# A change to a kernel

A Trainium2 kernel in raw Bass for eight cores. Each change is traced through the code before it is run; then its result is given, and at the end why.

## The inputs

The reference program's inputs, by name, type and shape, before any split over the cores:

~~~text
L0_attn_x: float32 [8, 2048, 2048]
L0_attn_Wi: float32 [128, 2048]
L0_attn_Wo: float32 [2048, 128]
L0_attn_A_log: float32 [128, 16]
L0_attn_Wb: float32 [16, 128]
L0_attn_Wc: float32 [16, 128]
L0_attn_Wdt: float32 [128, 128]
L0_attn_b_dt: float32 [128]
L0_attn_Wg: float32 [128, 2048]
L0_ffn_w_norm: float32 [2048]
L0_ffn_w_gv: float32 [16384, 2048]
L0_ffn_w_out: float32 [2048, 8192]
~~~

## The kernel

This version passes the check below. Parts that the changes do not touch are left out, as marked.

~~~python
import contextlib
import numpy as np
import concourse.bass as bass
import concourse.mybir as mybir
from concourse.bass_utils import run_bass_kernel_spmd
F32 = mybir.dt.float32
BF16 = mybir.dt.bfloat16
FP8 = mybir.dt.float8e4
FP16 = mybir.dt.float16
ALU = mybir.AluOpType
AF = mybir.ActivationFunctionType
AX = mybir.AxisListType
S = 2048
D = 2048
NSC = 128
KST = 16
H = 8192
TS = 512
NTS = S // TS
DC = D // 128
HC = H // 128
NT = S // 128
HALF = S // 2
# ... lines 24 to 30 stand in the diff
        self.n = 0
        self.items = []
        self.seen = {}
    def wait(self, *tokens):
        for tok in tokens:
            if tok is None:
                continue
            h, v = tok
            if self.seen.get(id(h), 0) >= v:
                continue
            self.seen[id(h)] = v
            self.items.append((None, h, v))
    def do(self, fn, count=True):
        if count:
            self.n += 1
        self.items.append((fn, self.h if count else None, 1))
        return (self.h, self.n)
    def dma(self, slot, fn):
        slot.n += 16
        self.items.append((fn, slot.h, 16))
        return (slot.h, slot.n)
# ... lines 52 to 63 left out
def build_program():
    nc = bass.Bass("TRN2", target_bir_lowering=False)
    st = contextlib.ExitStack()
    def din(name, shape):
        return nc.dram_tensor(name, shape, F32, kind="ExternalInput").ap()
    xq = din("xq", [NTS, 4, 128, 4 * TS])
    xn = din("xn", [NT, 128, D])
# ... lines 71 to 73 left out
    wbT = din("wbT", [NSC, KST])
    wcT = din("wcT", [NSC, KST])
    woT = din("woT", [NSC, D])
    alog = din("alog", [NSC, KST])
    bdt = din("bdt", [NSC, 1])
    wnrep = din("wnrep", [128, D])
    wgvt = din("wgvt", [HC, 2, 128, DC * 128])
    woutT = din("woutT", [HC, 128, D])
    out = nc.dram_tensor("out", [NT, 128, D], F32, kind="ExternalOutput").ap()
# ... lines 83 to 89 stand in the diff
    po = Queue(st, nc, "sPOOL")
    sp = Queue(st, nc, "sSP")
    def slot(name):
        return Slot(st, nc, name)
    def sb(stack, name, shape, dt, side="left"):
        return stack.enter_context(nc.sbuf_tensor(name, shape, dt, side=side))
    def ps(stack, name, shape, dt=F32):
        return stack.enter_context(nc.psum_tensor(name, shape, dt))
    onesf = sb(st, "onesf", [128, 128], F32)
    identf = sb(st, "identf", [128, 128], F32)
    identb = sb(st, "identb", [128, 128], BF16)
    magn = sb(st, "magn", [128, 1], F32)
    magp = sb(st, "magp", [128, 1], F32)
# ... lines 103 to 105 left out
    accg = sb(st, "accg", [128, 2 * HC], F32)
    acco = sb(st, "acco", [128, 2 * HC], F32)
    red2 = sb(st, "red2", [128, 2], F32)
    wsc = sb(st, "wsc", [128, 8], F32)
    st1 = sb(st, "st1", [128, 16 * NT], F32)
    hcl = sb(st, "hcl", [128, NT], F32)
    c1c = sb(st, "c1c", [128, NT], F32)
    c2c = sb(st, "c2c", [128, NT], F32)
    SUM, SSQ, MU, MU2, VAR, SD, RS, V1, V2, SD2, RI, GM, HM, RH, SR, SUMB = range(16)
    def col(kind, i, n=1):
# ... lines 116 to 127 stand in the diff
    rcount = [-NFRONT % RING]
    def ring_load(src):
        s = rcount[0] % RING
        rcount[0] += 1
        ap = rap[s]
        sp.wait(*rfree[s])
        tok = sp.dma(rslot[s], lambda e: e.dma_start(out=ap, in_=src))
        rfree[s] = []
        return s, ap, tok
    one = [slot(f"ld{i}") for i in range(4)]
# ... lines 138 to 145 left out
    wbc_b = sb(sB, "wbc_b", [NSC, 2 * KST], BF16, "right")
    alog_s = sb(sB, "alog_s", [NSC, KST], F32, "right")
    carry = sb(sB, "carry", [NSC, KST], F32, "right")
# ... lines 149 to 151 left out
    w_s = sb(sB, "w_s", [NSC, 2 * TS], F32, "right")
    sp2 = sb(sB, "sp2", [NSC, TS], F32, "right")
    ak = sb(sB, "ak", [NSC, 3 * TS], F32, "right")
    uk = sb(sB, "uk", [NSC, 2 * TS], F32, "right")
    stk = sb(sB, "stk", [NSC, 2 * TS], F32, "right")
# ... lines 157 to 163 stand in the diff
    wnb = sb(sA, "wnb", [128, D], F32)
    pA = contextlib.ExitStack()
    pz = ps(pA, "pz", [NSC, TS])
    pg = ps(pA, "pg", [NSC, TS])
    pb = ps(pA, "pb", [NSC, TS])
    pc = ps(pA, "pc", [NSC, TS])
    py = ps(pA, "py", [NSC, TS])
    pwo = ps(pA, "pwo", [128, 2 * TS])
    ptr = ps(pA, "ptr", [128, D // 2], BF16)
    xslot = [slot(f"xn{i}") for i in range(NX)]
    def chain(*fns):
        for f in fns:
            t = dv.do(f)
            dv.wait(t)
        return t
    t_small = None
    for ap, src in ((wdt_f[:], wdtT), (wbc_f[:, 0:KST], wbT), (wbc_f[:, KST:2 * KST], wcT),
                    (alog_s[:], alog), (bdt_s[:], bdt)):
# ... lines 182 to 184 left out
    po.wait(t_one)
# ... lines 186 to 188 left out
    po.wait(t_idf)
    t_idb = po.do(lambda e: e.tensor_copy(out=identb[:], in_=identf[:]))
    t_magp = dv.do(lambda e: e.memset(magp[:], MAGIC))
# ... lines 192 to 194 left out
    def cast_in(src, out, eng=dv):
        s, ap, tok = ring_load(src)
        eng.wait(tok)
# ... lines 198 to 204 left out
    def abs_act(n=1):
        for _ in range(n):
            i = g_next[0]
            if i >= len(g_tiles) - 2:
                return
            g_next[0] += 1
            s, ap, tok = ring_load(wgvt[g_tiles[i]])
            ac.wait(tok)
            t_absa[0] = ac.do(lambda e, ap=ap, i=i: e.activation(out=ap, in_=ap, func=AF.Abs,
                                                     accum_out=accg[:, i:i + 1]))
            rfree[s].append(t_absa[0])
    def abs_dve(n=1, keep=False):
        for _ in range(n):
# ... lines 218 to 221 left out
            s, ap, tok = ring_load(wgvt[g_tiles[i]])
            dv.wait(tok)
# ... lines 224 to 229 left out
    t_cast, t_zg, t_zb, t_gs, t_dtm, t_dt, t_w, t_sp = {}, {}, {}, {}, {}, {}, {}, {}
# ... lines 231 to 236 left out
    def zg_mm(q, c):
        pe.wait(t_cast[(q, c)], t_wib, t_wgb)
        if c == 0:
            pe.wait(t_w.get(q - 1), t_dt.get(q - 1))
# ... lines 241 to 246 left out
    def zg_out(q):
        ac.wait(t_zg[q], t_pcl.get(q - 2))
        t_zb[q] = ac.do(lambda e: e.copy(out=half(zbf, q), in_=pz[:]))
        ac.wait(t_ybf.get(q - 2))
# ... lines 251 to 253 left out
    def softplus(q):
        d = half(dt_s, q)
        ac.wait(t_dtm[q], t_small, t_akl.get(q - 2))
        ac.do(lambda e: e.activation(out=d, in_=pg[:], func=AF.Relu, bias=bdt_s[:]))
        ac.wait(t_dt.get(q - 1))
# ... lines 259 to 267 left out
    def dt_w(q):
# ... lines 269 to 271 left out
        dv.wait(t_dt[q], t_uk.get(16 * q - 17))
        t_w[q] = dv.do(lambda e: e.tensor_mul(out=half(w_s, q), in0=d, in1=pz[:]))
    NSTEP = 4 * KST
    t_ak, t_uk, t_st, t_p, t_pb, t_pc, t_y = {}, {}, {}, {}, {}, {}, {}
# ... lines 276 to 278 left out
    def emit_ak(t):
        q, k = divmod(t, KST)
        po.wait(t_na[0], t_dt[q], t_st.get(t - 3))
# ... lines 282 to 286 left out
    def emit_bc(t, dst, c, kept, after):
        q, k = divmod(t, KST)
        pe.wait(t_wbc, t_zb[q], after)
# ... lines 290 to 294 left out
    def emit_uk(t):
        q = t // KST
        dv.wait(t_pb[t], t_w[q])
        t_uk[t] = dv.do(lambda e: e.tensor_mul(out=half(uk, t), in0=half(w_s, q), in1=pb[:]))
    def scan_dve(t):
        q, k = divmod(t, KST)
        dv.wait(t_ak[t], t_uk[t], t_cy.get(t - KST), t_car)
# ... lines 302 to 306 left out
        dv.wait(t_st[t], t_pc[t], t_y.get(t - 2))
# ... lines 308 to 310 left out
    def scan_pe(t):
        q, k = divmod(t, KST)
        if t + 2 < NSTEP:
            emit_bc(t + 2, pb, 0, t_pb, t_uk[t + 1])
        if t + 1 < NSTEP:
            emit_bc(t + 1, pc, KST, t_pc, t_p[t])
        pe.wait(t_p[t], t_idf)
        if k == 0:
            pe.wait(t_ybf.get(q - 1))
        t_y[t] = pe.do(lambda e: e.matmul(py[:], identf[:], half(pk, t), start=(k == 0),
                                          stop=(k == KST - 1)))
    def y_out(q):
        dv.wait(t_y[16 * q + 15], t_gs[q], t_ysp.get(q - 1))
# ... lines 324 to 329 stand in the diff
    t_rt, t_stat, t_scl = {}, {}, {}
    t_xn, t_s1, t_sq, t_g, t_gm, t_t, t_qb, t_tr, t_ev, t_wol = {}, {}, {}, {}, {}, {}, {}, {}, {}, {}
    def rs(i):
        return res[:, (i % NX) * D:(i % NX + 1) * D]
    def qbi(i):
        return qb[:, (i % 2) * D:(i % 2 + 1) * D]
    def xload(i):
        if i < NT:
            ac.wait(t_qb.get(i - NX))
            t_xn[i] = ac.dma(xslot[i % NX], lambda e: e.dma_start(out=rs(i), in_=xn[i]))
    def wo_mm(i, h):
        q = i // 4
        pe.wait(t_ybf[q], t_wob, t_s1.get((i, 0) if h else (i - 1, 1)))
        for c in range(2):
            t_wol[(i, h)] = pe.do(lambda e, c=c: e.matmul(
                pwo[:, c * TS:(c + 1) * TS], half(ybf, q)[:, (i % 4) * 128:(i % 4 + 1) * 128],
                wo_s[:, (2 * h + c) * TS:(2 * h + c + 1) * TS], start=True, stop=True),
                count=(c == 1))
        if i % 4 == 3 and h == 1:
            t_wol[q] = t_wol[(i, h)]
    def add_res(i, h):
        r = rs(i)[:, h * 1024:(h + 1) * 1024]
        dv.wait(t_wol[(i, h)], t_xn[i])
        t_s1[(i, h)] = dv.do(lambda e: e.scalar_tensor_tensor(
            out=r, in0=pwo[:], scalar=1.0, in1=r, op0=ALU.mult, op1=ALU.add,
            accum_out=col(SUMB if h else SUM, i)))
    def square(i):
        ac.wait(t_s1[(i, 0)], t_s1[(i, 1)], t_sq.get(i - 1))
        t_sq[i] = ac.do(lambda e: e.activation(out=sqj[:], in_=rs(i), func=AF.Square,
                                               accum_out=col(SSQ, i)))
    def root(i0, k, dst, src):
        c = lambda kind: col(kind, i0, 2)
        ac.wait(t_stat[(i0, k)], t_eps)
        t_rt[(i0, k)] = ac.do(lambda e: e.activation(out=c(dst), in_=c(src), func=AF.Sqrt,
                                                     bias=epsc[:]))
# ... lines 365 to 402 left out
    def round_act(i):
        ac.wait(t_t[i], t_mag, t_tr.get((i - 2, 1)))
        t_qb[i] = ac.do(lambda e: e.activation(out=qbi(i), in_=rs(i), func=AF.Identity,
                                               bias=magn[:]))
    def trans(i, h):
        pe.wait(t_qb[i], t_idb, t_ev.get((i, 0) if h else (i - 1, 1)))
# ... lines 409 to 510 left out
    po.wait(t_wob)
# ... lines 512 to 523 left out
    for t in range(NSTEP + 16 + 6):
        q, k = divmod(t, KST)
        if t < NSTEP:
            scan_dve(t)
            scan_pe(t)
            if q + 1 < 4:
# ... lines 530 to 533 left out
                elif k == 10:
                    zg_out(q + 1)
                elif k == 11:
                    softplus(q + 1)
                elif k == 13:
# ... lines 539 to 546 stand in the diff
                y_out(q)
                wo_mm(4 * q, 0)
        elif t >= NSTEP + 8:
            abs_dve(1)
        if t == NSTEP + 3:
            dv.wait(t_ak[NSTEP - 1], t_y[NSTEP - 1], t_pc[NSTEP - 1], t_ysp[3], (dv.h, dv.n))
            sB.close()
            Ta = sb(sQ, "Ta", [128, 3 * 8 * TS], FP16, "right")
            Bop = [bops(0, Ta), None]
            tsum = bsums(0, Ta)
# ... lines 557 to 559 left out
    dv.wait(t_ev[(NT - 1, 1)], t_qb[NT - 1], t_s1[(NT - 1, 1)], t_wol[3])
    sA.close()
    Tb = sb(sQ, "Tb", [128, 3 * 8 * TS], FP16, "right")
    sA = contextlib.ExitStack()
    dg = sb(sA, "dg", [128, 2 * TS], F32)
# ... lines 565 to 567 left out
    for b in range(NTS):
# ... lines 569 to 577 left out
        pe.wait(t, t_one, t_c1[b - 2] if b >= 2 else t_uk[NSTEP - 1], t_p[NSTEP - 1])
# ... lines 579 to 590 left out
    pe.wait(t, t_one, t_s1[(NT - 1, 1)])
# ... lines 592 to 597 left out
    t_mq = chain(lambda e: e.tensor_scalar_mul(out=wsc[:, 2:3], in0=wsc[:, 0:1], scalar1=1.0 / QB),
                 lambda e: e.tensor_scalar(out=c1c[:], in0=hcl[:], scalar1=wsc[:, 2:3],
                                           scalar2=None, op0=ALU.mult))
    t_pend = [t_ev[(NT - 1, 1)], t_mq, (pe.h, pe.n), (ac.h, ac.n), t_ysp[3]]
    pA.close()
    sA.close()
    sR.close()
    sF = contextlib.ExitStack()
    Mx = sb(sF, "Mx", [128, S], F32)
    NW = 3
    wop = sb(sF, "wop", [128, NW * 7 * 1024], FP8)
    wa21 = sb(sF, "wa21", [128, 1024], FP8)
    sn = sb(sF, "sn", [128, 4 * TS], F32)
# ... lines 611 to 618 stand in the diff
    oslot = [slot(f"qs{i}") for i in range(NO)]
    hslot = [slot(f"half{i}") for i in range(NHALF)]
    hfree = [[] for _ in range(NHALF)]
    hcount = [4]
    def half_load(src):
        s = hcount[0] % NHALF
        hcount[0] += 1
        ap = ring[:, s * 1024:(s + 1) * 1024]
        sp.wait(*hfree[s])
        tok = sp.dma(hslot[s], lambda e: e.dma_start(out=ap, in_=src))
        hfree[s] = []
        return s, ap, tok
# ... lines 631 to 633 left out
    GATE, VAL = 1, 0
# ... lines 635 to 644 left out
    def tern_half(jp, h, i, src=None, eng=None):
        s, ap, tok = src or half_load(wsrc(jp, h, i))
        eng = eng or po
        eng.wait(tok, t_mq)
# ... lines 649 to 651 left out
        ac.wait(t, t_as.get("A21") if i == 2 else None, before(jp, h))
        t_A[(jp, h, i)] = ac.do(lambda e: e.activation(out=out, in_=ap, func=AF.Sign,
                                                       bias=magn[:], saturate=False))
        hfree[s].append(t_A[(jp, h, i)])
    t_as = {}
    def wsums(jp, h):
        A = lambda n: aop(jp, h, n)
        def tt(o, x, y, op):
            t_as[(jp, h, o)] = dv.do(lambda e: e.tensor_tensor(out=A(o), in0=x, in1=y, op=op,
                                                                    saturate=False))
            return t_as[(jp, h, o)]
# ... lines 663 to 667 left out
        t = tt("S2", A("S1"), A("A11"), ALU.subtract)
        dv.wait(t)
        tt("S4", A("A12"), A("S2"), ALU.subtract)
    o_abs, t_qo, t_os = {}, {}, {}
    def osrc(i):
        return woutT[i // 2][:, (i % 2) * 1024:(i % 2 + 1) * 1024]
    def abs_half(i):
        s, ap, tok = half_load(osrc(i))
        ac.wait(tok)
# ... lines 677 to 699 stand in the diff
        t = dv.do(lambda e: e.tensor_reduce(out=red2[:, 1:2], in_=acco[:], axis=AX.X, op=ALU.add))
        pe.wait(t)
        t = pe.do(lambda e: e.matmul(bank[:, 0:1], onesf[:], red2[:, 1:2], start=True, stop=True))
        dv.wait(t)
        t_so[0] = chain(lambda e: e.tensor_scalar(
            out=wsc[:, 3:4], in0=bank[:, 0:1], scalar1=1.0 / (H * D), scalar2=EPS,
            op0=ALU.mult, op1=ALU.max))
        t_rd_o[0] = t_so[0]
        t_so[0] = chain(lambda e: e.reciprocal(out=wsc[:, 4:5], in_=wsc[:, 3:4]),
# ... lines 709 to 712 left out
    CH = (("P1", PA, "A11", "B11", True), ("P7", PD, "S3", "T3", True),
# ... lines 714 to 717 left out
    t_pr, t_sn, t_x, t_y, t_e, t_u, t_us, t_ua, t_mxx = {}, {}, {}, {}, {}, {}, {}, {}, {}
# ... lines 719 to 721 left out
    def products(n, xs):
        jp, tp, h = n // 4, (n // 2) % 2, 1 - n % 2
        for x in xs:
            name, b, a, t2, first = CH[x]
            if b == PA:
                pe.wait({"P1": t_y.get(n - 2), "P6": t_sn.get((n, "p1")),
                         "P5": t_sn.get((n, "u2"))}[name])
                if name == "P1":
                    pe.wait(t_sn.get((n - 2, "u4")), t_rd_o[0])
            elif b == PD:
                pe.wait(t_red.get(0) if n == NSET - 1 else None)
                pe.wait(t_x.get(n - 2) if first else t_sn[(n, "p7")])
            else:
                pe.wait((t_x if b == PB else t_y).get(n - 2))
            pe.wait(t_A[(jp, h, A_TOK[a])] if a in A_TOK else t_as[(jp, h, a)])
            pe.wait(t_T[(tp, int(t2[1]))] if t2[0] == "T" else None)
            w, m, o = aop(jp, h, a), Bop[tp][t2], bank(h, b)
            for k in range(8):
                t_pr[(n, name)] = pe.do(lambda e, k=k, w=w, m=m, o=o, first=first: e.matmul(
                    o, w[:, k * 128:(k + 1) * 128], m[:, k * TS:(k + 1) * TS],
                    start=(first and k == 0), stop=(k == 7), skip_group_check=not first),
                    count=(k == 7))
            if n == 4 * (HC // 4) - 1 and x == 2:
                mean_o(bank(GATE, PC))
        if tp == 1 and xs[-1] == 6:
            t_setend[(jp, h)] = t_pr[(n, "P5")]
    SN = {"p1": (0, "P1", PA), "u2": (1, "P6", PA), "u4": (2, "P5", PA), "p7": (3, "P7", PD)}
    def snap(n, name):
        h = 1 - n % 2
        i, prod, b = SN[name]
        ac.wait(t_pr[(n, prod)], (t_x if i < 2 else t_y).get(n - 1))
# ... lines 753 to 760 left out
    def combine(n, v):
        h, p, snv, sgv, uv, m, q = parts(n, v)
        o = sgv if h == GATE else uv
        if v == 0:
            dv.wait(t_pr[(n, "P2")], t_pr[(n, "P4")], t_sn[(n, "p1")], t_sn[(n, "u2")])
        else:
            dv.wait(t_pr[(n, "P3")], t_pr[(n, "P5")], t_sn[(n, "p7")], t_sn[(n, "u4")])
        dv.wait(t_mxx.get((n - 1, v)) if h == GATE else t_us.get(m - NU))
# ... lines 769 to 786 left out
    def through(n, v):
# ... lines 788 to 791 left out
        else:
            jp = n // 4
            ac.wait(t_u[m])
            t_us[m] = ac.dma(uslot[m % NU], lambda e: e.dma_start(
                out=u_sp[4 * q:4 * q + 4, jp].rearrange("t p w -> p t w"),
                in_=uv.rearrange("p (t w) -> p t w", t=4)))
            t_ua[m] = ac.do(lambda e: e.activation(out=sgv, in_=uv, func=AF.Abs))
    def largest(n, v):
        h, p, snv, sgv, uv, m, q = parts(n, v)
        o = Mx[:, q * TS:(q + 1) * TS].rearrange("p (t w) -> p t w", t=4)
        a = sgv.rearrange("p (t j w) -> p j t w", j=2, t=4)
        dv.wait(t_ua[m], t_mx0, t_mxx.get((n - 4, v)))
# ... lines 804 to 821 stand in the diff
        pe.wait(*(t_mxx[(n, v)] for n in (NSET - 3 + 2 * g,) for v in (0, 1)),
                t_x[NSET - 3 + 2 * g], t_y[NSET - 3 + 2 * g])
        for i in range(8):
            t_tr2[g] = pe.do(lambda e, i=i: e.transpose(
                bank2(h, 0)[:, i * 128:(i + 1) * 128],
                Mx[:, (8 * g + i) * 128:(8 * g + i + 1) * 128], identf[:]), count=(i == 7))
        dv.wait(t_tr2[g])
        t_red[g] = dv.do(lambda e: e.tensor_reduce(
            out=hcl[:, 8 * g:8 * g + 8].rearrange("p (t w) -> p t w", w=1),
            in_=bank2(h, 0).rearrange("p (t w) -> p t w", t=8), axis=AX.X, op=ALU.max))
# ... lines 832 to 834 left out
    def stage_scales(g):
        s = slice(8 * g, 8 * g + 8)
        c = lambda kind: col(kind, 8 * g, 8)
        dv.wait(t_red[g])
        t_sc[g] = chain(
            lambda e: e.tensor_mul(out=c2c[:, s], in0=hcl[:, s], in1=c1c[:, s]),
            lambda e: e.tensor_scalar_max(out=c2c[:, s], in0=c2c[:, s], scalar1=EPS),
            lambda e: e.reciprocal(out=hcl[:, s], in_=c2c[:, s]),
            lambda e: e.scalar_tensor_tensor(out=hcl[:, s], in0=hcl[:, s], scalar=QB,
                                             in1=c1c[:, s], op0=ALU.mult, op1=ALU.mult),
            lambda e: e.tensor_scalar(out=c2c[:, s], in0=c2c[:, s], scalar1=wsc[:, 5:6],
                                      scalar2=None, op0=ALU.mult),
            lambda e: e.tensor_scalar_mul(out=c(V1), in0=c(RS), scalar1=2.0),
            lambda e: e.scalar_tensor_tensor(out=c(V2), in0=c(MU), scalar=-1.0, in1=c(V1),
                                             op0=ALU.mult, op1=ALU.mult),
# ... lines 850 to 860 stand in the diff
            pe.wait(t_dgs[(g, k)], t_red[g], t_x[NSET - 2 + g], t_y[NSET - 2 + g])
            o = bank2(h, 2 - 2 * k)
# ... lines 863 to 869 stand in the diff
                    out=s2b[:, 2 * g * TS:2 * (g + 1) * TS], in_=o))
            else:
# ... lines 872 to 966 stand in the diff
                  dv if i % 2 == 0 else po)
    wsums(0, GATE)
    NSET = 2 * HC
    n_o = [0, 0]
    def job(n, i):
        jp, s = divmod(n, 4)
        if s in (0, 2) or jp == HC // 2 - 1:
            if jp < HC // 4:
# ... lines 975 to 981 left out
    for n in range(NSET):
# ... lines 983 to 1013 left out
        snap(n, "u2")
        if n == 0:
            tern_half(0, VAL, 3)
            t_mx0 = po.do(lambda e: e.memset(Mx[:], 0.0))
            wsums(0, VAL)
        if n == 0:
            job(n, 0)
        job(n, 1)
        job(n, 2)
        job(n, 3)
# ... lines 1024 to 1095 stand in the diff
    blk = st.enter_context(nc.Block())
    blk.tensor(pe.emit)
    blk.vector(dv.emit)
    blk.scalar(ac.emit)
    blk.gpsimd(po.emit)
    blk.sync(sp.emit)
# ... lines 1102 to 1133 left out
~~~

## The check

Each version is built for the chip and then run in the instruction-level simulator with its race detector on. The run must end, and the outputs must be finite and agree with the reference within bounds. A version can fail by a data race, a semaphore race, a deadlock, NaN or inf, wrong values, a read of memory that it has not written, or a refusal by the build. The simulator fills memory that was never written with NaN and refuses most reads of bytes that still belong to an earlier tile.

## Change 1, to the kernel above

~~~diff
--- before.py
+++ after.py
@@ -24,7 +24,7 @@
 EPS = 1e-5
 QB = 127.0
 MAGIC = 12582912.0
-RING = 5
+RING = 4
 class Queue:
     def __init__(self, stack, nc, name):
         self.h = stack.enter_context(nc.semaphore(name))
@@ -83,7 +83,8 @@
     u_sp = nc.dram_tensor("u_sp", [NT, HC // 2, 128, 256], F32, kind="Internal").ap()
     y_sp = nc.dram_tensor("y_sp", [NSC, S], F32, kind="Internal").ap()
     wo_sp = nc.dram_tensor("wo_sp", [NSC, D], BF16, kind="Internal").ap()
-    qo_sp = nc.dram_tensor("qo_sp", [HC, 128, D // 2], BF16, kind="Internal").ap()
+    wq_sp = nc.dram_tensor("wq_sp", [2, 4, 128, 8 * 7 * 256], BF16, kind="Internal").ap()
+    r_sp = nc.dram_tensor("r_sp", [NT, 128, D // 2], F32, kind="Internal").ap()
     pe = Queue(st, nc, "sPE")
     dv = Queue(st, nc, "sDVE")
     ac = Queue(st, nc, "sACT")
@@ -116,12 +117,12 @@
         return st1[:, kind * NT + i:kind * NT + i + n]
     sQ = contextlib.ExitStack()
     q1 = sb(sQ, "q1", [128, NTS * DC * TS], FP16)
-    NHALF = 5
+    NHALF = 4
     ring = sb(sQ, "ring", [128, NHALF * 1024], F32)
     sR = contextlib.ExitStack()
-    ringb = sb(sR, "ringb", [128, 3 * 2048], F32)
+    ringb = sb(sR, "ringb", [128, 2 * 2048], F32)
     rap = [ring[:, 0:2048], ring[:, 2048:4096]] + [ringb[:, i * 2048:(i + 1) * 2048]
-                                                   for i in range(3)]
+                                                   for i in range(2)]
     rslot = [slot(f"ring{i}") for i in range(RING)]
     rfree = [[] for _ in range(RING)]
     NFRONT = 2 + 16 + 1 + 2 * HC - 2
@@ -157,7 +158,7 @@
     pk = sb(sB, "pk", [NSC, 2 * TS], F32, "right")
     yf = sb(sB, "yf", [NSC, TS], F32, "right")
     ybf = sb(sA, "ybf", [NSC, 2 * TS], BF16)
-    NX = 3
+    NX = 4
     res = sb(sA, "res", [128, NX * D], F32)
     qb = sb(sA, "qb", [128, 2 * D], BF16)
     sqj = sb(sA, "sqj", [128, D], BF16)
@@ -324,6 +325,7 @@
         t_yf[q] = dv.do(lambda e: e.tensor_mul(out=yf[:], in0=py[:], in1=half(gsil, q)))
         dv.wait(t_yf[q], t_wol.get(q - 2))
         t_ybf[q] = dv.do(lambda e: e.tensor_copy(out=half(ybf, q), in_=yf[:]))
+    def y_store(q):
         po.wait(t_yf[q])
         t_ysp[q] = po.dma(one[2], lambda e: e.dma_start(
             out=y_sp[:, q * TS:(q + 1) * TS], in_=yf[:]))
@@ -539,8 +541,10 @@
                     dt_w(q + 1)
         if t + 2 < NSTEP:
             emit_ak(t + 2)
+        if t % KST == 1 and 0 < q <= 4:
+            y_store(q - 1)
+        abs_act(2 if t < NSTEP and t % 4 == 3 else 1)
         roots(t)
-        abs_act(2 if t < NSTEP and t % 4 == 3 else 1)
         tiles(t)
         if t < NSTEP:
             if k == KST - 1:
@@ -611,8 +615,8 @@
     sg = sb(sF, "sg", [128, 4 * TS], F32)
     NU = 3
     ub = sb(sF, "ub", [128, NU * 2 * TS], F32)
-    NO = 4
-    qo_t = sb(sF, "qo_t", [128, NO * 1024], FP8)
+    NO = 2
+    qo_t = sb(sF, "qo_t", [128, NO * 7 * TS], FP8)
     pF = contextlib.ExitStack()
     pvg = ps(pF, "pvg", [128, 8 * TS])
     uslot = [slot(f"us{i}") for i in range(NU)]
@@ -677,23 +681,32 @@
         o_abs[i] = ac.do(lambda e: e.activation(out=ap, in_=ap, func=AF.Abs,
                                                 accum_out=acco[:, i:i + 1]))
         hfree[s].append(o_abs[i])
-    def tern_o(i):
-        s, ap, tok = half_load(osrc(i))
+    def tern_o(k):
+        p, r = divmod(k, 2)
+        dp, j = divmod(p, HC // 2)
+        s, ap, tok = half_load(osrc(2 * (j + r * HC // 2) + dp))
         ac.wait(tok, t_so[0], t_magp)
         t = ac.do(lambda e: e.activation(out=ap, in_=ap, func=AF.Identity, scale=wsc[:, 4:5],
                                          bias=magp[:]))
-        if i >= 1:
-            store_o(i - 1)
-        ac.wait(t, t_os.get(i - NO))
-        t_qo[i] = ac.do(lambda e: e.activation(out=qo_t[:, (i % NO) * 1024:(i % NO + 1) * 1024],
-                                               in_=ap, func=AF.Sign, bias=magn[:],
-                                               saturate=False))
-        hfree[s].append(t_qo[i])
-    def store_o(i):
-        ac.wait(t_qo[i])
-        t_os[i] = ac.dma(oslot[i % NO], lambda e: e.dma_start(
-            out=qo_sp[i // 2][:, (i % 2) * 512:(i % 2 + 1) * 512],
-            in_=qo_t[:, (i % NO) * 1024:(i % NO + 1) * 1024].bitcast(BF16)))
+        ac.wait(t, t_os.get(p - NO))
+        tile = qo_t[:, (p % NO) * 7 * TS:(p % NO + 1) * 7 * TS]
+        t_qo[k] = ac.do(lambda e: e.activation(out=tile[:, r * 1024:(r + 1) * 1024], in_=ap,
+                                               func=AF.Sign, bias=magn[:], saturate=False))
+        hfree[s].append(t_qo[k])
+        if r == 1:
+            b = lambda i: tile[:, i * TS:(i + 1) * TS]
+            tt = lambda o, u, v: po.do(lambda e: e.tensor_tensor(
+                out=b(o), in0=b(u), in1=b(v), op=ALU.subtract, saturate=False))
+            po.wait(t_qo[k - 1], t_qo[k])
+            t1 = tt(4, 1, 0)
+            t3 = tt(6, 3, 1)
+            po.wait(t1)
+            t2 = tt(5, 3, 4)
+            po.wait(t2, t3)
+            po.wait(tt(1, 2, 5))
+            t_os[p] = po.dma(oslot[p % NO], lambda e: e.dma_start(
+                out=wq_sp[dp, j // 8][:, (j % 8) * 1792:(j % 8 + 1) * 1792],
+                in_=tile.bitcast(BF16)))
     t_so = [None]
     def mean_o(bank):
         dv.wait(o_abs[2 * HC - 1])
@@ -804,18 +817,29 @@
         t = dv.do(lambda e: e.tensor_max(out=o, in0=a[:, 0], in1=o))
         dv.wait(t)
         t_mxx[(n, v)] = dv.do(lambda e: e.tensor_max(out=o, in0=a[:, 1], in1=o))
+    GB = 8 * 7 * TS
     qoa = q1[:].bitcast(FP8)
+    wgr = [qoa[:, 0:GB], qoa[:, 32768:32768 + GB], None, None]
+    yr = qoa[:, GB:32768].bitcast(BF16)
+    uu = qoa[:, 32768 + GB:65536].bitcast(F32)
     s2b = c1b
-    yr, wo2 = ring[:, 3072:4096].bitcast(BF16), ring[:, 4096:5120].bitcast(BF16)
-    ta32 = Ta[:, 0:4 * D].bitcast(F32)
-    dg2 = ta32[:, D:2 * D]
-    q2c = ([Ta[:, 4 * D + k * 1024:4 * D + (k + 1) * 1024].bitcast(BF16) for k in range(4)] +
-           [Tb[:, k * 1024:(k + 1) * 1024].bitcast(BF16) for k in range(12)])
-    qslot = [slot(f"qo{i}") for i in range(16)]
-    stslot = [slot(f"ust{i}") for i in range(3)]
+    aops = [Ta[:, 0:7 * 1024], Tb[:, 0:7 * 1024]]
+    wo2 = Ta[:, 7168:8192].bitcast(BF16)
+    y32 = Ta[:, 8192:12288].bitcast(F32)
+    sqd = Tb[:, 7168:8192].bitcast(BF16)
+    lts = [None, Tb[:, 8192:12288].bitcast(F32)]
+    dg2 = [Ta[:, 0:4096].bitcast(F32), lts[1]]
+    wslot = [slot(f"wq{i}") for i in range(8)]
+    stslot = [slot(f"ust{i}") for i in range(4)]
     ltslot = [slot(f"lnt{i}") for i in range(2)]
+    rhslot = slot("rh")
+    wo2slot = slot("wo2")
     otslot = [slot(f"out{i}") for i in range(2)]
-    t_qo_in, t_ust, t_q2, t_mm2, t_lnt, t_out, t_r2, t_rd = {}, {}, {}, {}, {}, {}, {}, {}
+    ohslot = slot("outh")
+    NG = 64
+    t_row = [None]
+    t_w, t_ust, t_mul, t_add, t_A2, t_pd, t_fr = {}, {}, {}, {}, {}, {}, {}
+    t_lt, t_r, t_sq2, t_lst, t_rh, t_wo2, t_Y = {}, {}, {}, {}, {}, {}, {}
     t_red, t_tr2, t_sc, t_dgs, t_rows, t_s2b, t_yr = {}, {}, {}, {}, {}, {}, {}
     t_y0 = [None]
     def stage_max(g, h):
@@ -850,11 +874,12 @@
             lambda e: e.reciprocal(out=c(HM), in_=c2c[:, s]),
             lambda e: e.tensor_mul(out=c(HM), in0=c(HM), in1=c(V1)))
     def stage_diags(g):
-        dv.wait(t_sc[g], t_rows.get(0), t_pr[(NSET - 3, "P5")])
+        dv.wait(t_sc[g], t_rows.get(0), t_pr[(NSET - (3 if g == 0 else 1), "P5")])
+        dg = dg2[g]
         for k, ap in enumerate((hcl, col(HM, 0, NT))):
             for i in range(8):
                 t_dgs[(g, k)] = dv.do(lambda e, i=i, k=k, ap=ap: e.tensor_scalar(
-                    out=dg2[:, (8 * k + i) * 128:(8 * k + i + 1) * 128], in0=identf[:],
+                    out=dg[:, (8 * k + i) * 128:(8 * k + i + 1) * 128], in0=identf[:],
                     scalar1=ap[:, 8 * g + i:8 * g + i + 1], scalar2=None, op0=ALU.mult))
     def stage_rows(g, h):
         for k in (0, 1):
@@ -863,7 +888,7 @@
             for b in range(2):
                 t = t_rows[g] = pe.do(lambda e, b=b, o=o, k=k: e.matmul(
                     o[:, b * TS:(b + 1) * TS], onesf[:],
-                    dg2[:, (2 * k + b) * TS:(2 * k + b + 1) * TS], start=True, stop=True))
+                    dg2[0][:, (2 * k + b) * TS:(2 * k + b + 1) * TS], start=True, stop=True))
             if k == 0:
                 ac.wait(t, t_e[(NSET - 2, 0)], t_e[(NSET - 2, 1)])
                 t_s2b[g] = ac.do(lambda e, o=o: e.copy(
@@ -872,95 +897,267 @@
                 dv.wait(t, t_y0[0])
                 t_yr[g] = dv.do(lambda e, o=o: e.tensor_mul(
                     out=yr[:, 2 * g * TS:2 * (g + 1) * TS],
-                    in0=ta32[:, 2 * g * TS:2 * (g + 1) * TS], in1=o))
+                    in0=y32[:, 2 * g * TS:2 * (g + 1) * TS], in1=o))
     def first_loads():
         for f in hfree:
             sp.wait(*f)
-        sp.wait(t_pr[(NSET - 3, "P5")], *(t_os[i] for i in range(2 * HC - NO, 2 * HC)))
-        t_y0[0] = sp.dma(one[3], lambda e: e.dma_start(out=ta32[:, 0:S], in_=y_sp))
-        t_y0[0] = sp.dma(one[3], lambda e: e.dma_start(out=wo2, in_=wo_sp))
-        for b in range(4):
-            load_qo(b)
-    def load_u(i, c):
-        m = 8 * i + c
-        if m == 0:
+        sp.wait(t_pr[(NSET - 3, "P5")], *(t_os[p] for p in range(HC - NO, HC)))
+        t_y0[0] = sp.dma(one[3], lambda e: e.dma_start(out=y32, in_=y_sp))
+        load_wo2(0)
+        load_u(0)
+        load_w(0, 0)
+    def load_wo2(dp):
+        t_wo2[dp] = sp.dma(wo2slot, lambda e: e.dma_start(out=wo2,
+                                                         in_=wo_sp[:, dp * 1024:(dp + 1) * 1024]))
+    def load_w(dp, g):
+        for h in range(2):
+            t_w[(dp, g, h)] = sp.dma(wslot[2 * g + h], lambda e, h=h: e.dma_start(
+                out=wgr[g][:, h * GB // 2:(h + 1) * GB // 2].bitcast(BF16),
+                in_=wq_sp[dp, g][:, h * GB // 4:(h + 1) * GB // 4]))
+    def split(G):
+        return G // 32, (G // 4) % 8, G % 4
+    PARTS = ((0, 0), (0, 1), (1, 0), (1, 1))
+    AOPS = {"A11": 0, "A12": 1, "A22": 2, "A21": 3, "S1": 3, "S2": 4, "S3": 5, "S4": 6}
+    USER = {"A11": "P1", "A12": "P2", "A22": "P4", "A21": "P5", "S2": "P6", "S3": "P7", "S4": "P3"}
+    def a2(G, name):
+        c = AOPS[name] * 1024
+        return aops[G % 2][:, c:c + 1024]
+    def load_u(G):
+        if G >= NG:
+            return
+        dp, v, g = split(G)
+        if G == 0:
             sp.wait(*(t_us[k] for k in range(NSET - 2 - NU, NSET - 2)))
-        sp.wait(t_q2.get(m - 3))
-        t_ust[m] = sp.dma(stslot[m % 3], lambda e: e.dma_start(
-            out=ring[:, (m % 3) * 1024:(m % 3 + 1) * 1024].rearrange("p (j w) -> p j w", j=4),
-            in_=u_sp[i, 4 * c:4 * c + 4].rearrange("j p w -> p j w")))
-    def load_qo(b):
-        if b == 4:
-            sp.wait(t_pr[(NSET - 1, "P5")])
-        o = (qoa if b < 8 else qob)[:, b % 8 * 4 * D:(b % 8 + 1) * 4 * D]
-        t_qo_in[b] = sp.dma(qslot[b], lambda e: e.dma_start(
-            out=o.bitcast(BF16).rearrange("p (j w) -> p j w", j=4),
-            in_=qo_sp[4 * b:4 * b + 4].rearrange("j p w -> p j w")))
-    def quant(i, c):
-        m = 8 * i + c
-        uc = ring[:, (m % 3) * 1024:(m % 3 + 1) * 1024]
-        u3 = uc.rearrange("p (j w) -> p j w", j=8)
-        sc = s2b[:, i * 128:(i + 1) * 128].rearrange("p (j w) -> p j w", j=1).broadcast_to(
-            (128, 8, 128))
-        dv.wait(t_ust[m], t_s2b[i // 8])
-        t = dv.do(lambda e: e.tensor_tensor(out=u3, in0=u3, in1=sc, op=ALU.mult))
-        dv.wait(t, t_mm2.get(i - 2), t_pr[(NSET - (3 if m < 4 else 1), "P5")])
-        t_q2[m] = dv.do(lambda e: e.tensor_scalar(
-            out=q2c[(i % 2) * 8 + c], in0=uc, scalar1=MAGIC, scalar2=-MAGIC, op0=ALU.add,
-            op1=ALU.add))
-    def po_(i):
-        return pvg[:, (i % 2) * D:(i % 2 + 1) * D]
-    def lt(i):
-        return ta32[:, (i % 2) * D:(i % 2 + 1) * D]
-    def mm2_begin(i):
-        pe.wait(t_rd.get(i - 2), t_yr[i // 8], t_s2b[i // 8], t_y0[0],
-                t_yr.get(1), t_s2b.get(1))
-        for b in range(4):
-            pe.do(lambda e, b=b: e.matmul(
-                po_(i)[:, b * TS:(b + 1) * TS], yr[:, i * 128:(i + 1) * 128],
-                wo2[:, b * TS:(b + 1) * TS], start=True, stop=False), count=False)
-    def mm2(i, c):
-        pe.wait(t_q2[8 * i + c])
-        for j in range(8 * c, 8 * c + 8):
-            if i == 0 and j % 4 == 0:
-                pe.wait(t_qo_in[j // 4])
-            w = (qoa if j < HC // 2 else qob)[:, j % (HC // 2) * D:(j % (HC // 2) + 1) * D]
-            for b in range(4):
-                t = pe.do(lambda e, j=j, b=b, w=w: e.matmul(
-                    po_(i)[:, b * TS:(b + 1) * TS],
-                    q2c[(i % 2) * 8 + c][:, j % 8 * 128:(j % 8 + 1) * 128],
-                    w[:, b * TS:(b + 1) * TS],
-                    start=False, stop=(j == HC - 1)), count=(j == HC - 1 and b == 3))
-        t_mm2[i] = t
-    def load_ln(i):
-        sp.wait(t_out.get(i - 2), t_yr[1])
-        t = sp.dma(ltslot[i % 2], lambda e: e.dma_start(out=lt(i), in_=xn[i]))
-        ac.wait(t)
-        t_lnt[i] = ac.do(lambda e: e.activation(out=lt(i), in_=lt(i), func=AF.Identity,
-                                                scale=col(V1, i), bias=col(V2, i)))
-    def finish(i):
-        dv.wait(t_mm2[i], t_lnt[i])
-        t_r2[i] = dv.do(lambda e: e.scalar_tensor_tensor(
-            out=lt(i), in0=po_(i), scalar=c2c[:, i:i + 1], in1=lt(i), op0=ALU.mult, op1=ALU.add,
-            accum_out=col(SUM, i)))
-        ac.wait(t_r2[i])
-        t_rd[i] = ac.do(lambda e: e.activation(out=po_(i), in_=lt(i), func=AF.Square,
-                                               accum_out=col(SSQ, i)))
-        c = lambda k: col(k, i)
-        dv.wait(t_r2[i])
-        chain(lambda e: e.tensor_scalar_mul(out=c(MU), in0=c(SUM), scalar1=1.0 / D),
+        if G == 16:
+            sp.wait(*(t_us[k] for k in range(NSET - NU, NSET)))
+        for k, (a, b) in enumerate(PARTS):
+            sp.wait(t_A2.get((G - 1, k)))
+            t_ust[(G, k)] = sp.dma(stslot[k], lambda e, k=k, a=a, b=b: e.dma_start(
+                out=ring[:, k * 1024:(k + 1) * 1024].rearrange("p (j w) -> p j w", j=4),
+                in_=u_sp[2 * v + a, 4 * (4 * b + g):4 * (4 * b + g) + 4].rearrange(
+                    "j p w -> p j w")))
+    def mult(G):
+        if G >= NG:
+            return
+        dp, v, g = split(G)
+        for k, (a, b) in enumerate(PARTS):
+            i = 2 * v + a
+            u3 = ring[:, k * 1024:(k + 1) * 1024].rearrange("p (j w) -> p j w", j=8)
+            sc = s2b[:, i * 128:(i + 1) * 128].rearrange("p (j w) -> p j w", j=1).broadcast_to(
+                (128, 8, 128))
+            dv.wait(t_ust[(G, k)], t_s2b[0 if i < 8 else 2 + (i - 8) // 4])
+            t_mul[(G, k)] = dv.do(lambda e, u3=u3, sc=sc: e.tensor_tensor(
+                out=u3, in0=u3, in1=sc, op=ALU.mult))
+    def rounds(G):
+        if G >= NG:
+            return
+        for k in range(4):
+            uc = ring[:, k * 1024:(k + 1) * 1024]
+            ac.wait(t_mul[(G, k)], t_magp)
+            t_add[(G, k)] = ac.do(lambda e, uc=uc: e.activation(
+                out=uc, in_=uc, func=AF.Identity, bias=magp[:]))
+        for k, (a, b) in enumerate(PARTS):
+            name = f"A{a + 1}{b + 1}"
+            uc = ring[:, k * 1024:(k + 1) * 1024]
+            ac.wait(t_add[(G, k)], t_pd.get((G - 2, USER[name])), t_A2.get((G - 2, "S4")),
+                    t_rows[0] if G == 0 else t_pr[(NSET - 1, "P5")] if G == 1 else None)
+            t_A2[(G, k)] = t_A2[(G, name)] = ac.do(lambda e, uc=uc, name=name: e.activation(
+                out=a2(G, name), in_=uc, func=AF.Identity, bias=magn[:]))
+    def asums(G):
+        if G >= NG:
+            return
+        def tt(o, x, y, op):
+            dv.wait(t_pd.get((G - 2, USER.get(o, "P5"))))
+            t_A2[(G, o)] = dv.do(lambda e: e.tensor_tensor(out=a2(G, o), in0=a2(G, x),
+                                                           in1=a2(G, y), op=op))
+            return t_A2[(G, o)]
+        dv.wait(*(t_A2[(G, k)] for k in range(4)))
+        t = tt("S3", "A11", "A21", ALU.subtract)
+        dv.wait(t)
+        t = tt("S1", "A21", "A22", ALU.add)
+        dv.wait(t)
+        t = tt("S2", "S1", "A11", ALU.subtract)
+        dv.wait(t)
+        tt("S4", "A12", "S2", ALU.subtract)
+    def prep(G):
+        mult(G)
+        rounds(G)
+        asums(G)
+    SEQ = (("P1", "A11", 0), ("P2", "A12", 2), ("P6", "S2", 5), ("P7", "S3", 6), ("P5", "S1", 4),
+           ("P4", "A22", 1), ("P3", "S4", 3))
+    YB = {"P2": (0, 0), "P3": (0, 1), "P4": (1, 0), "Y": (1, 1)}
+    BK = {"P1": 0, "P2": 1, "P6": 2, "P7": 3, "P5": 4, "P4": 5, "P3": 6, "Y": 7}
+    def bk2(name):
+        return pvg[:, BK[name] * TS:(BK[name] + 1) * TS]
+    def wo_y(G, name, stop):
+        dp, v, g = split(G)
+        a, b = YB[name]
+        i = 2 * v + a
+        pe.wait(t_yr[0 if i < 8 else 2 + (i - 8) // 4], t_wo2[dp], t_fr.get((G // 4 - 1, name)),
+                t_row[0] if name == "Y" else None)
+        t_Y[(G, name)] = pe.do(lambda e: e.matmul(bk2(name), yr[:, i * 128:(i + 1) * 128],
+                                                  wo2[:, b * TS:(b + 1) * TS], start=True,
+                                                  stop=stop))
+    def group(G):
+        dp, v, g = split(G)
+        if G == 0:
+            pe.wait(t_s2b[0], t_yr[0])
+        for n, (name, an, w) in enumerate(SEQ):
+            pe.wait(t_A2[(G, an)])
+            if g == 0:
+                pe.wait(t_fr.get((G // 4 - 1, name)))
+                if G == 0 and n == 4:
+                    pe.wait(t_x[NSET - 1], t_y[NSET - 1])
+                if name in YB:
+                    wo_y(G, name, False)
+            for j in range(8):
+                if v == 0 and j % 4 == 0:
+                    pe.wait(t_w[(dp, g, j // 4)])
+                o = (j * 7 + w) * TS
+                t_pd[(G, name)] = pe.do(lambda e, j=j, o=o, an=an, name=name: e.matmul(
+                    bk2(name), a2(G, an)[:, j * 128:(j + 1) * 128], wgr[g][:, o:o + TS],
+                    start=(g == 0 and j == 0 and name not in YB), stop=(g == 3 and j == 7)),
+                    count=(j == 7))
+        if g == 3:
+            wo_y(G, "Y", True)
+    def ltap(v, a, b=None):
+        o = lts[v % 2]
+        return o[:, a * 1024:(a + 1) * 1024] if b is None else \
+            o[:, a * 1024 + b * TS:a * 1024 + (b + 1) * TS]
+    def load_lt(V):
+        dp, v = divmod(V, 8)
+        sp.wait(t_lst.get(V - 2))
+        for a in range(2):
+            i = 2 * v + a
+            t = sp.dma(ltslot[V % 2], lambda e, a=a, i=i: e.dma_start(
+                out=ltap(V, a), in_=xn[i][:, dp * 1024:(dp + 1) * 1024]))
+        t_lt[V] = t
+    def scale_lt(V):
+        v = V % 8
+        for a in range(2):
+            i = 2 * v + a
+            ac.wait(t_lt[V])
+            t_lt[(V, a)] = ac.do(lambda e, a=a, i=i: e.activation(
+                out=ltap(V, a), in_=ltap(V, a), func=AF.Identity, scale=col(V1, i),
+                bias=col(V2, i)))
+    def combos(V):
+        dp, v = divmod(V, 8)
+        G = 4 * V + 3
+        u2, u3 = uu[:, 0:TS], uu[:, TS:2 * TS]
+        def add(a, b, src, tok, last=False):
+            i = 2 * v + a
+            dv.wait(tok, t_lt[(V, a)], t_r.get((V, a, b)))
+            kw = {"accum_out": accg[:, (2 * dp + b) * 16 + i:(2 * dp + b) * 16 + i + 1]} if last else {}
+            t_r[(V, a, b)] = dv.do(lambda e: e.scalar_tensor_tensor(
+                out=ltap(V, a, b), in0=src, scalar=c2c[:, i:i + 1], in1=ltap(V, a, b),
+                op0=ALU.mult, op1=ALU.add, **kw))
+            return t_r[(V, a, b)]
+        def tt(o, x, y, *toks):
+            dv.wait(*toks)
+            t = dv.do(lambda e: e.tensor_add(out=o, in0=x, in1=y))
+            dv.wait(t)
+            return t
+        pd = lambda name: t_pd[(G, name)]
+        fr = lambda name, t: t_fr.__setitem__((V, name), t)
+        t_c = ac_copy(V, u3)
+        fr("P1", t_c)
+        add(0, 0, u3, t_c)
+        fr("P2", add(0, 0, bk2("P2"), pd("P2"), True))
+        fr("P6", tt(u2, bk2("P6"), u3, pd("P6")))
+        fr("P7", tt(u3, bk2("P7"), u2, pd("P7")))
+        tt(u2, bk2("P5"), u2, pd("P5"))
+        add(1, 1, u3, None)
+        fr("P5", add(1, 1, bk2("P5"), pd("P5")))
+        fr("P4", add(1, 0, bk2("P4"), pd("P4")))
+        add(1, 0, u3, None, True)
+        fr("P3", add(0, 1, bk2("P3"), pd("P3")))
+        add(0, 1, u2, None, True)
+        fr("Y", add(1, 1, bk2("Y"), t_Y[(G, "Y")], True))
+    def ac_copy(V, o):
+        ac.wait(t_pd[(4 * V + 3, "P1")], t_r.get((V - 1, 1, 0)))
+        t = t_fr[(V, "P1c")] = ac.do(lambda e: e.copy(out=o, in_=bk2("P1")))
+        return t
+    def squares(V):
+        dp, v = divmod(V, 8)
+        for a in range(2):
+            i = 2 * v + a
+            ac.wait(t_r[(V, a, 0)], t_r[(V, a, 1)], t_sq2.get((V, 0)), t_sq2.get((V - 1, 1)))
+            t_sq2[(V, a)] = ac.do(lambda e, a=a, i=i: e.activation(
+                out=sqd, in_=ltap(V, a), func=AF.Square,
+                accum_out=acco[:, 16 * dp + i:16 * dp + i + 1]))
+        if dp == 0:
+            for a in range(2):
+                po.wait(t_r[(V, a, 0)], t_r[(V, a, 1)], t_sq2[(V, 1)])
+                t_lst[V] = po.dma(otslot[V % 2], lambda e, a=a: e.dma_start(
+                    out=r_sp[2 * v + a], in_=ltap(V, a)))
+    def load_rh(V):
+        v = V % 8
+        sp.wait(t_rh.get(("out", V - 1)), t_yr[3], t_lst[6], t_lst[7])
+        for a in range(2):
+            t_rh[V] = sp.dma(rhslot, lambda e, a=a: e.dma_start(
+                out=y32[:, a * 1024:(a + 1) * 1024], in_=r_sp[2 * v + a]))
+    def normal(V):
+        v = V % 8
+        i = 2 * v
+        c = lambda k: col(k, i, 2)
+        ag = lambda k: accg[:, k * 16 + i:k * 16 + i + 2]
+        dv.wait(t_r[(V, 0, 0)], t_r[(V, 1, 1)], t_r[(V, 0, 1)], t_r[(V, 1, 0)])
+        chain(lambda e: e.tensor_add(out=c(SUM), in0=ag(0), in1=ag(1)),
+              lambda e: e.tensor_add(out=c(SUM), in0=c(SUM), in1=ag(2)),
+              lambda e: e.tensor_add(out=c(SUM), in0=c(SUM), in1=ag(3)),
+              lambda e: e.tensor_scalar_mul(out=c(MU), in0=c(SUM), scalar1=1.0 / D),
               lambda e: e.tensor_mul(out=c(MU2), in0=c(MU), in1=c(MU)))
-        dv.wait(t_rd[i])
-        t = chain(lambda e: e.scalar_tensor_tensor(out=c(VAR), in0=c(SSQ), scalar=1.0 / D,
+        dv.wait(t_sq2[(V, 0)], t_sq2[(V, 1)], t_sq2[(V - 8, 1)])
+        t = chain(lambda e: e.tensor_add(out=c(SSQ), in0=acco[:, i:i + 2],
+                                         in1=acco[:, 16 + i:18 + i]),
+                  lambda e: e.scalar_tensor_tensor(out=c(VAR), in0=c(SSQ), scalar=1.0 / D,
                                                    in1=c(MU2), op0=ALU.mult, op1=ALU.subtract))
         ac.wait(t)
         t = ac.do(lambda e: e.activation(out=c(SD), in_=c(VAR), func=AF.Sqrt, bias=epsc[:]))
         dv.wait(t)
-        chain(lambda e: e.reciprocal(out=c(RS), in_=c(SD)))
-        t = dv.do(lambda e: e.tensor_scalar(out=lt(i), in0=lt(i), scalar1=c(MU), scalar2=c(RS),
-                                            op0=ALU.subtract, op1=ALU.mult))
-        po.wait(t)
-        t_out[i] = po.dma(otslot[i % 2], lambda e: e.dma_start(out=out[i], in_=lt(i)))
+        t = chain(lambda e: e.reciprocal(out=c(RS), in_=c(SD)),
+                  lambda e: e.scalar_tensor_tensor(out=c(RI), in0=c(MU), scalar=-1.0, in1=c(RS),
+                                                   op0=ALU.mult, op1=ALU.mult))
+        for a in range(2):
+            rh = y32[:, a * 1024:(a + 1) * 1024]
+            ac.wait(t, t_rh[V])
+            th = ac.do(lambda e, a=a, rh=rh: e.activation(
+                out=rh, in_=rh, func=AF.Identity, scale=col(RS, i + a), bias=col(RI, i + a)))
+            tl = dv.do(lambda e, a=a: e.tensor_scalar(
+                out=ltap(V, a), in0=ltap(V, a), scalar1=col(RS, i + a), scalar2=col(RI, i + a),
+                op0=ALU.mult, op1=ALU.add))
+            po.wait(th)
+            t_rh[("out", V)] = po.dma(ohslot, lambda e, a=a, rh=rh: e.dma_start(
+                out=out[i + a][:, 0:1024], in_=rh))
+            po.wait(tl)
+            t_lst[V] = po.dma(otslot[V % 2], lambda e, a=a: e.dma_start(
+                out=out[i + a][:, 1024:2048], in_=ltap(V, a)))
+    def late_max(b):
+        pe.wait(*(t_mxx[(NSET - 1, v)] for v in (0, 1)), t_x[NSET - 1], t_y[NSET - 1],
+                t_red.get(("late", b - 1)))
+        for i in range(4):
+            t = pe.do(lambda e, i=i: e.transpose(
+                bk2("Y")[:, i * 128:(i + 1) * 128],
+                Mx[:, (8 + 4 * b + i) * 128:(8 + 4 * b + i + 1) * 128], identf[:]),
+                count=(i == 3))
+        t_tr2[1] = t
+        dv.wait(t)
+        t_red[1] = t_red[("late", b)] = dv.do(lambda e: e.tensor_reduce(
+            out=hcl[:, 8 + 4 * b:12 + 4 * b].rearrange("p (t w) -> p t w", w=1),
+            in_=bk2("Y").rearrange("p (t w) -> p t w", t=4), axis=AX.X, op=ALU.max))
+    def late_row(k, b, after):
+        pe.wait(t_dgs[(1, k)], after, t_fr.get((0, "Y")))
+        t = t_rows[1] = pe.do(lambda e: e.matmul(
+            bk2("Y"), onesf[:], dg2[1][:, (2 * k + b) * TS:(2 * k + b + 1) * TS], start=True,
+            stop=True))
+        s = slice((2 + b) * TS, (3 + b) * TS)
+        if k == 0:
+            ac.wait(t)
+            t_s2b[2 + b] = ac.do(lambda e: e.copy(out=s2b[:, s], in_=bk2("Y")))
+            return t_s2b[2 + b]
+        dv.wait(t, t_y0[0])
+        t_yr[2 + b] = dv.do(lambda e: e.tensor_mul(out=yr[:, s], in0=y32[:, s], in1=bk2("Y")))
+        return t_yr[2 + b]
     for i in (0, 2, 1, 3):
         s, ap, tok = w_tok[(i // 2, GATE)]
         tern_half(0, GATE, i, (2 * s + i % 2, ap[:, (i % 2) * 1024:(i % 2 + 1) * 1024], tok),
@@ -1024,72 +1221,95 @@
         if n >= 1 and n % 2 == 0:
             largest(n - 1, 0)
         if n == NSET - 2:
-            store_o(2 * HC - 1)
             largest(n - 1, 1)
             first_loads()
         products(n, [4])
         if n == NSET - 2:
             stage_max(0, VAL)
         if n == NSET - 1:
+            products(n, [5])
             stage_rows(0, GATE)
-            for c in range(2):
-                load_u(0, c)
-                quant(0, c)
-            load_u(0, 2)
+            prep(0)
         combine(n, 0)
         if n == NSET - 2:
             stage_scales(0)
         elif n >= 1 and n % 2 == 0:
             largest(n - 1, 1)
-        products(n, [5, 6])
+        products(n, [5, 6] if n < NSET - 1 else [6])
         snap(n, "u4")
     combine(NSET - 1, 1)
     through(NSET - 1, 0)
     through(NSET - 1, 1)
     largest(NSET - 1, 0)
     largest(NSET - 1, 1)
-    for b in (4, 5):
-        load_qo(b)
-    load_u(0, 3)
-    for b in (6, 7):
-        load_qo(b)
-    quant(0, 2)
-    quant(0, 3)
-    mm2_begin(0)
-    mm2(0, 0)
-    mm2(0, 1)
-    stage_max(1, VAL)
-    t_bnd = [t_tr2[1], (dv.h, dv.n), (ac.h, ac.n), (po.h, po.n)]
+    sp.wait(t_pr[(NSET - 1, "P5")])
+    load_w(0, 1)
+    load_u(1)
+    t_bnd = [(dv.h, dv.n), (ac.h, ac.n), (po.h, po.n)]
     t_bnd += [t_us[m] for m in range(NSET - NU, NSET)]
-    t_bnd += [t_os[i] for i in range(2 * HC - NO, 2 * HC)]
+    mult(1)
+    rounds(1)
+    group(0)
+    late_max(0)
+    asums(1)
     sF.close()
     s2 = contextlib.ExitStack()
-    qob = sb(s2, "qob", [128, HC // 2 * D], FP8)
+    lts[0] = sb(s2, "lt0", [128, D], F32)
+    qob = sb(s2, "qob", [128, 2 * GB], FP8)
+    wgr[2], wgr[3] = qob[:, 0:GB], qob[:, GB:2 * GB]
     sp.wait(*t_bnd)
+    load_w(0, 2)
+    load_u(2)
+    mult(2)
+    rounds(2)
+    group(1)
+    late_max(1)
+    asums(2)
     stage_scales(1)
     stage_diags(1)
-    for c in range(4, 8):
-        load_u(0, c)
-        load_qo(2 * c)
-        load_qo(2 * c + 1)
-        quant(0, c)
-        mm2(0, c - 2)
-        if c == 5:
-            stage_rows(1, VAL)
-    mm2(0, 6)
-    mm2(0, 7)
-    for i in range(NT):
-        if i:
-            mm2_begin(i)
-            for c in range(8):
-                mm2(i, c)
-        load_ln(i)
-        if i + 1 < NT:
-            for c in range(8):
-                load_u(i + 1, c)
-                quant(i + 1, c)
-        finish(i)
-    sp.wait(t_out[NT - 1], t_out[NT - 2])
+    load_w(0, 3)
+    load_u(3)
+    sp.wait(t_red[1])
+    load_lt(0)
+    scale_lt(0)
+    mult(3)
+    rounds(3)
+    group(2)
+    asums(3)
+    t_row[0] = late_row(0, 0, None)
+    for G in range(3, NG):
+        dp, v, g = split(G)
+        V = G // 4
+        load_u(G + 1)
+        if g == 1 and V > 1:
+            load_lt(V)
+        if g == 1 and dp == 1:
+            load_rh(V)
+        group(G)
+        if v == 7 and dp == 0:
+            sp.wait(t_pd[(G, "P3")])
+            load_w(1, g)
+            if g == 3:
+                sp.wait(t_Y[(G, "Y")])
+                load_wo2(1)
+        mult(G + 1)
+        rounds(G + 1)
+        if g == 3:
+            combos(V)
+        asums(G + 1)
+        if g == 3:
+            squares(V)
+            if dp == 1:
+                normal(V)
+        if g == 2 and V > 1:
+            scale_lt(V)
+        if 4 <= G < 7:
+            t_row[0] = late_row((G - 3) // 2, (G - 3) % 2, t_row[0])
+        if G == 6:
+            sp.wait(t_row[0])
+            load_lt(1)
+            scale_lt(1)
+    sp.wait(t_lst[15], t_lst[14], t_rh[("out", 15)])
     s2.close()
     pF.close()
     sQ.close()
~~~

### Trace

1. Hunks in order.
- `RING`, `NHALF` 5→4; `ringb` loses a slot; `NX` 3→4.
- `qo_sp` gives way to `wq_sp` and `r_sp`.
- `y_store` is split from `y_out`; `abs_act` moves before `roots`.
- `qo_t` becomes two tiles of 3584 fp8; `tern_o` adds four Pool subtractions and a Pool store on `oslot`.
- New views `wgr`, `yr`, `uu` in `q1`; `aops`, `wo2`, `y32`, `sqd`, `lts[1]`, `dg2` in `Ta`/`Tb`; new slots.
- The second matmul becomes seven products plus `Y` over `pvg` banks 0–7, 64 groups.
- Tail: `products(n, [5])` earlier, new `t_bnd`, `lt0` and a smaller `qob`, new loop.

2. Ring indices. `NFRONT` = 145 and `-145 % 4` = 3, so load 146 has count 148, slot 0, and the next slot 1. `2 * s + i % 2` stays in 0..3. `hcount = [4]` now starts at slot 0, which holds kept weights. Can a half load overwrite them? The four `tern_half(0, GATE, …)` calls precede the set loop and append `t_A` to `hfree`, which `sp.wait(*hfree[s])` takes. Lines 631–633 are left out.

3. `y_store` fires at t = 17, 33, 49, 65; t = 81 has q = 5. `y_out(q)` at t = 16q+15 finds `t_ysp[q-1]`, set at 16q+1. `t_ysp[3]` exists before t = 67.

4. Space. Front phase: −4 −8 +8 KiB. `sF` phase: +3072 −4096 bytes. `s2`: 8192 + 57344 = 65536 bytes, the size of the old `qob`. No phase grows.

5. `tern_o`. k = 0, 1 load rows 0 and 32 of half 0; k = 127 gives p = 63, dp = 1, j = 31, `osrc(127)`. Blocks: b0 = B11, b1 = B12, b2 = B21, b3 = B22, b4 = B12−B11 = T1, b6 = B22−B12 = T3, b5 = B22−T1 = T2, b1 = B21−T2 = −T4. The overwrite of b1 follows waits on `t1`, `t2`, `t3`, its readers among them. The store follows `po.wait(tt(1, 2, 5))`; tile reuse waits `t_os.get(p - NO)`. Values lie within ±4, small integers. All Pool operands are in SBUF; on fp8 `tensor_tensor` on GpSimd the Trainium skill does not say. 8 × 1792 = 14336 matches `wq_sp`, and each `load_w` half is 7168 bf16 on both sides.

6. Algebra. `load_u` brings hidden chunks 32b+8g+j, matching weight row j + 32r in group j//8. `SEQ` pairs A11·b0, A12·b2, S2·b5, S3·b6, S1·b4, A22·b1, S4·b3. `combos` forms C11 = P1+P2, u2 = P1+P6, u3 = u2+P7, u2 += P5, C22 = u3+P5+Y, C21 = P4+u3, C12 = P3+u2. With b1 = −T4 the sign of P4 is right. `YB` seeds each quadrant once, with `start=True` from `wo_y` and no second start in those banks. Sums reach at most 508 in magnitude, integers within fp16's exact range.

7. `first_loads` at n = 126. Does `t_us[125]` exist? `largest(125, 1)` just before reads `t_ua[m]`, set beside `t_us[m]` in `through`; `parts` is left out, but keys ending at 127 fit m = 124, 125 for set 125. `wgr[0]` and `yr` lie in `qoa[0:32768]`, behind `t_pr[(NSET - 3, "P5")]` directly or through `t_y0`. `wgr[1]` follows `sp.wait(t_pr[(NSET - 1, "P5")])`. `uu` is first written by `ac_copy(0)` after P1 of group 3. G = 16, the first use of token tile 8, waits `t_us` 125..127.

8. `aops`. `dg2[0]` overlaps `aops[0]`; `rounds(0)` waits `t_rows[0]`. `rounds(1)` writes `Tb` after P5 of set 127. For G ≥ 2, each write waits its PE reader in G−2 (`USER`, P5 for S1/A21) and `t_A2[(G-2, "S4")]`. Group G−2 is emitted earlier: `group(0)` before `rounds(2)`, `group(1)` before `rounds(3)`. Ring quarters reload after `t_A2[(G-1, k)]`.

9. PSUM at `group(0)`. Banks 0–3 wait `t_s2b[0], t_yr[0]`; banks 4–6 add `t_x[127], t_y[127]`. This needs GATE in banks 0–3. `bank` is left out. The removed `mm2_begin(0)` wrote `po_(0)`, banks 0–3, on those same tokens, while `stage_max(1, VAL)` waited for set 127, which fixes VAL in banks 4–7. Later column sets wait `t_fr`; for P5 that is the second of its two reads.

10. Bank 7 in order: `late_max(0)`, reduce, `late_max(1)` (waits `("late", 0)`), reduce, `late_row(0, 0)` (its `t_dgs` follows `stage_scales(1)`, which waits `t_red[1]`), `wo_y(3, "Y")` on `t_row[0]`, `combos(0)`, then rows (0,1), (1,0), (1,1) at G = 4, 5, 6 chained by `after` and `t_fr[(0, "Y")]`, then `wo_y(7, "Y")` on `t_yr[3]`. The Trainium skill, PSUM page, makes two engines in one bank an error; every hand-over here carries a token. `t_s2b[2]`, `t_yr[2]` are first needed at G = 16.

11. `t_bnd` drops `t_tr2[1]` and the `t_os` tokens. Can `load_w(0, 2)` hit `Mx` while `late_max` still transposes it? `Mx` is first in `sF`, 8192 bytes, and `lt0` is first in `s2`, 8192 bytes, so `qob` begins past `Mx`. `load_lt(0)` follows `sp.wait(t_red[1])`, which is after both transposes. `wop`, `qo_t` and `ub` were covered by SP's waits on P5 of 127, `t_os[62..63]` and `t_us`. `load_lt(1)` overwrites `dg2[1]` only after `sp.wait(t_row[0])` at G = 6.

12. `combos` hazards. `ac_copy` waits `t_r[(V-1, 1, 0)]`, the last reader of `u3`. The VectorE rewrite of `u3` follows the waited `tt(u2…)` and the waited first `add`. Each in-place `add` waits `t_r[(V, a, b)]`. `scale_lt(V)` is emitted before `combos(V)` for V = 0, 1 (G = 6), 2 (G = 10) and 15 (G = 62). `accg` columns reach 63, `acco` 31, each written before `normal` reads it.

13. Shared DMA semaphores. The Trainium skill, DMA page, warns that a partial count can be met by the wrong transfer. `ltslot`, `rhslot`, `otslot` and `ohslot` carry two DMAs per use, and every kept token is the second, a multiple of 32. The next pair starts only after that wait: `t_lst.get(V - 2)`, `("out", V - 1)`. `load_rh(8)` at G = 33 waits `t_lst[6]`, `t_lst[7]` (128 each, all of `r_sp`) and `t_yr[3]`, the last reader of `y32`. `load_w(1, g)` waits P3 of G = 28+g; `load_wo2(1)` waits `t_Y[(31, "Y")]`. The final wait covers all three output slots.

14. Deadlock. Every token names an instruction emitted earlier in one global order, so the waits form no cycle.

15. No fault follows from the printed lines. The riskiest new access is `load_w(0, 2)` beside the live `Mx`, closed by `lts[0] = sb(s2, "lt0", [128, D], F32)` standing first. Open points are fp8 arithmetic on GpSimd and the omitted lines near `hcount`. The version should pass.

Verdict before the run: it passes the check (chance of passing: 77 in 100).

### Result

The version passed the check. It also gave the right result on a Trainium2 chip.

## Why change 1 passed

A near version failed with a data race:

~~~text
PsumBankConflict: PSUM bank conflict (core 0): Activation READ(pvg) and the earlier DVE READ(pvg) both use PSUM bank 0, partitions 0-31, and nothing orders them: the earlier instruction is DVE instruction #1640 and engine Activation is only synchronized with DVE instructions through #1639.
[cut]
~~~

From that version to this one:

~~~diff
--- before.py
+++ after.py
@@ -1060,10 +1060,9 @@
         pd = lambda name: t_pd[(G, name)]
         fr = lambda name, t: t_fr.__setitem__((V, name), t)
-        add(0, 0, bk2("P1"), pd("P1"))
+        t_c = ac_copy(V, u3)
+        fr("P1", t_c)
+        add(0, 0, u3, t_c)
         fr("P2", add(0, 0, bk2("P2"), pd("P2"), True))
-        t_c = ac_copy(V, u3)
-        t = tt(u2, bk2("P6"), u3, pd("P6"), t_c)
-        fr("P1", t)
-        fr("P6", t)
+        fr("P6", tt(u2, bk2("P6"), u3, pd("P6")))
         fr("P7", tt(u3, bk2("P7"), u2, pd("P7")))
         tt(u2, bk2("P5"), u2, pd("P5"))
~~~

The weak point is PSUM bank 0 (`bk2("P1")`) in `combos`. P1 is needed twice: for C11 and for `u2`. Here only ScalarE reads the bank, in `t_c = ac_copy(V, u3)`, which waits on `t_pd[(4 * V + 3, "P1")]`. VectorE takes P1 from SBUF in `add(0, 0, u3, t_c)`. `fr("P1", t_c)` holds the next group's P1 matmul until the copy ends.

The near version read the bank from VectorE in `add(0, 0, bk2("P1"), pd("P1"))`, and `ac_copy` read it too. `ac_copy` waits only on the PE token and on `t_r.get((V - 1, 1, 0))`, so no wait orders the two reads. The message names the engines, `pvg`, bank 0, partitions 0-31 and instruction numbers, but no code line. In `combos` of the near version these are the only two reads of bank 0, and the edit that removes one of them passes, so they are the pair. The ids fit: `rounds(G + 1)` waits on the last `t_mul` of `mult(G + 1)` (likely #1639), and that `add` was the next VectorE instruction (likely #1640).

The rule is in the message and in the Trainium skill, "PSUM — Partial Sum Buffer", and they agree: two engines in one bank and quadrant at once collide, read against read included. `ac_copy` is unchanged between the two versions; it is safe here because the VectorE read is gone. No chip run of the near version is shown.

The trace in hindsight. Steps 9 to 13 carried the forecast, but none checked the place where the near version broke. Step 12 tests `ac_copy` only for `u3`, and step 9 names the release of P5, not P1. Neither asks which engines read bank 0. The riskiest access named in step 15, `load_w(0, 2)` beside `Mx`, is a different place.

Step 2 (`hcount`), step 7 (`parts`) and step 9 (`bank`) rested on left-out lines; step 9 inferred the bank layout from removed code. The simulator pass settles these for the check. The correct chip result settles step 5's doubt on fp8 `tensor_tensor` on GpSimd for this kernel.

To carry over. When a change uses one PSUM product in two places, list every engine that reads its bank and find a wait between ScalarE and VectorE even if both only read. One copy to SBUF that serves both uses removes the pair.
